# A change to a kernel

A Trainium2 kernel in Tile for eight cores. Each change is traced through the code before it is run; then its result is given, and at the end why.

## The inputs

From the reference program:

~~~python
kernel_name = 'mk_prb_d1_jaxref_r4_78d7f6'
_drawn_inputs = setup_float32
def setup_float32(seed: int=0):
    np.random.seed(seed)
    _w = jnp.asarray
    def _L0_attn_setup():
        import jax, jax.numpy as jnp
        import numpy as np
        D_MODEL = 256
        D_STATE = 16
        D_CONV = 4
        EXPAND = 2
        D_INNER = D_MODEL * EXPAND
        B_SZ = 2
        SEQ = 1024
        key = jax.random.key(0)
        ks = jax.random.split(key, 11)
        rn = lambda i, shape, scale=1.0: jax.random.normal(ks[i], shape, jnp.float32) * scale
        return {'x': rn(0, (B_SZ, SEQ, D_MODEL)), 'W_in': rn(1, (D_MODEL, D_INNER), D_MODEL ** (-0.5)), 'b_in': rn(2, (D_INNER,), 0.01), 'conv_w': rn(3, (D_INNER, 1, D_CONV), 0.1), 'conv_b': rn(4, (D_INNER,), 0.01), 'A': rn(5, (D_STATE, D_STATE), 0.1), 'Bp': rn(6, (D_STATE,)), 'Cp': rn(7, (D_STATE,)), 'Dp': rn(8, (1,)), 'W_out': rn(9, (D_INNER, D_MODEL), D_INNER ** (-0.5)), 'b_out': rn(10, (D_MODEL,), 0.01)}
    _L0_attn_in = _L0_attn_setup()
    def _L0_ffn_setup():
        import jax, jax.numpy as jnp
        import numpy as np
        NUM_HEADS = 16
        TOP_K = 2
        key = jax.random.key(0)
        ks = jax.random.split(key, 5)
        B, S, D, E = (4, 512, 256, 8)
        scale = 0.02
        return {'x': jax.random.normal(ks[0], (B, S, D), dtype=jnp.float32), 'W_qkv': jax.random.normal(ks[1], (D, 3 * D), dtype=jnp.float32) * scale, 'b_qkv': jnp.zeros((3 * D,), dtype=jnp.float32), 'W_gate': jax.random.normal(ks[2], (D, E), dtype=jnp.float32) * scale, 'b_gate': jnp.zeros((E,), dtype=jnp.float32), 'W_experts': jax.random.normal(ks[3], (E, D, D), dtype=jnp.float32) * scale, 'b_experts': jnp.zeros((E, D), dtype=jnp.float32)}
    _L0_ffn_in = _L0_ffn_setup()
    _d = {'L0_attn_x': _L0_attn_in['x'], 'L0_attn_W_in': _L0_attn_in['W_in'], 'L0_attn_b_in': _L0_attn_in['b_in'], 'L0_attn_conv_w': _L0_attn_in['conv_w'], 'L0_attn_conv_b': _L0_attn_in['conv_b'], 'L0_attn_A': _L0_attn_in['A'], 'L0_attn_Bp': _L0_attn_in['Bp'], 'L0_attn_Cp': _L0_attn_in['Cp'], 'L0_attn_Dp': _L0_attn_in['Dp'], 'L0_attn_W_out': _L0_attn_in['W_out'], 'L0_attn_b_out': _L0_attn_in['b_out'], 'L0_ffn_W_qkv': _L0_ffn_in['W_qkv'], 'L0_ffn_b_qkv': _L0_ffn_in['b_qkv'], 'L0_ffn_W_gate': _L0_ffn_in['W_gate'], 'L0_ffn_b_gate': _L0_ffn_in['b_gate'], 'L0_ffn_W_experts': _L0_ffn_in['W_experts'], 'L0_ffn_b_experts': _L0_ffn_in['b_experts']}
    _x0 = _d['L0_attn_x']
    _d['L0_attn_x'] = jax.random.normal(jax.random.fold_in(jax.random.key(0), 1), (8, 512, 256), dtype=_x0.dtype)
    del _x0
    return _d
def setup_float32(seed=0):
    import zlib
    import numpy as np
    out = dict(_drawn_inputs(seed))
    spreads = {'L0_ffn_b_qkv': (0.0, 0.1),
     'L0_ffn_b_gate': (0.0, 0.273),
     'L0_ffn_b_experts': (0.0, 0.361)}
    factors = {'L0_attn_b_in': 8.0, 'L0_attn_b_out': 6.082, 'L0_ffn_W_qkv': 4.433}
    for name, (base, spread) in spreads.items():
        noise = np.random.default_rng([zlib.crc32(name.encode()), seed]).standard_normal(out[name].shape)
        drawn = base * np.exp(spread * noise) if base else spread * noise
        out[name] = jnp.asarray(drawn.astype(out[name].dtype))
    for name, factor in factors.items():
        out[name] = (out[name] * factor).astype(out[name].dtype)
    return out
def setup_inputs():
    return {k: jnp.asarray(v).astype(jnp.bfloat16) for k, v in setup_float32(0).items()}
~~~

## The kernel

This version passes the check below. Lines that stand in the diff are not repeated here, as marked.

~~~python
import concourse.bass as bass
import concourse.tile as tile
from concourse import mybir
from concourse.libnrt import PhysicalAddress, get_dma_mask_from_physical, logical_to_physical_core_id
BF = mybir.dt.bfloat16
F32 = mybir.dt.float32
ALU = mybir.AluOpType
AF = mybir.ActivationFunctionType
# ... lines 9 to 15 stand in the diff
    nc = tc.nc
# ... lines 17 to 25 stand in the diff
            _gather(tc, nc, outs[0], o_sb, every)
def _gather(tc, nc, out, o_sb, every):
    ts = bass.ts
    with tc.collective(replica_groups=[list(range(8))], shared_outs=[e[:] for e in every], sems=4) as cc:
        for arm in tc.SwitchCoreId([ENG.Pool, ENG.SP], n=128):
            rank = arm.logical % 8
            base = arm.logical - rank
            dst = PhysicalAddress.from_phys(logical_to_physical_core_id(base))
            if rank == 0:
                cc.wait_entry_barrier(synchronizes=[e[:] for e in every])
                total = 0
                for r in range(1, 8):
                    m = get_dma_mask_from_physical(logical_to_physical_core_id(base + r), dst.phys)
                    total += bin(m).count("1")
                for s in range(4):
                    nc.sync.dma_start(out=out[0, ts(s, 128), :], in_=o_sb[s][:])
                    cc.wait_inc(cc.sems[s], total, acquire=[every[s][:]])
                    nc.sync.dma_start(out=out[1:8, ts(s, 128), :].rearrange("r p d -> p r d"), in_=every[s][:])
            else:
                mask = get_dma_mask_from_physical(int(arm) % 128, dst.phys)
                for s in range(4):
                    cc.remote_dma(every[s][:, rank - 1, :], o_sb[s][:], remote_sem=cc.sems[s],
                                  pid=dst.pnc, routing_id=dst.rid, dma_engine_mask=mask)
def _body(tc, nc, ins, cp, wp, ptp, scp, mmp):
    ts = bass.ts
    V, P, S, T = nc.vector, nc.gpsimd, nc.scalar, nc.tensor
    kp = nc.dram_tensor("kp_scratch", [1, 640], BF)
    cd = nc.dram_tensor("c_scratch", [32, 128], BF)
# ... lines 54 to 84 stand in the diff
    wg = cp.tile([128, 2, 8], BF, name="wg")
    P.dma_start(out=wg[:], in_=ins["L0_ffn_W_gate"][:, :].rearrange("(c p) n -> p c n", p=128))
    bg = cp.tile([128, 8], BF, name="bg")
    P.dma_start(out=bg[:], in_=ins["L0_ffn_b_gate"][:].unsqueeze(0).broadcast_to([128, 8]))
    ones_f = cp.tile([128, 4, 2], F32, name="ones_f")
    P.memset(ones_f[:], 1.0)
    blk = cp.tile([128, 4, 2], F32, name="blk")
    P.affine_select(out=blk[:], in_=ones_f[:], pattern=[[-32, 4], [-16, 2]], base=0, channel_multiplier=1,
                    compare_op=ALU.is_ge, fill=0.0)
    P.affine_select(out=blk[:], in_=blk[:], pattern=[[32, 4], [16, 2]], base=15, channel_multiplier=-1,
# ... lines 95 to 111 stand in the diff
    nc.sync.dma_start(out=cb_bf[:, :, 0], in_=ins["L0_attn_conv_b"][:].rearrange("(c p) -> p c", p=128))
# ... lines 113 to 126 stand in the diff
    xn = cp.tile([128, 4, 256], BF, name="xn")
    xnT = cp.tile([128, 2, 512], BF, name="xnT")
    for h in range(2):
        for s in (2 * h, 2 * h + 1):
            V.bn_stats(out=st6[:, s, :], in_=x_sb[:, s, :])
# ... lines 132 to 271 stand in the diff
        nc.sync.dma_start(out=cd[:, :], in_=csb[:])
# ... lines 273 to 437 stand in the diff
~~~

## The check

Each version is built for the chip and then run in the instruction-level simulator with its race detector on. The run must end, and the outputs must be finite and agree with the reference within bounds. A version can fail by a data race, a semaphore race, a deadlock, NaN or inf, wrong values, a read of memory that it has not written, or a refusal by the build. The simulator fills memory that was never written with NaN and refuses most reads of bytes that still belong to an earlier tile. Tile gives a tile its slot at its first write; tiles of one tag take their slots in the order in which the code first writes them, while other ready work may be reordered; a deadlock over slots is found when the kernel is built.

## Change 1, to the kernel above

~~~diff
--- before.py
+++ after.py
@@ -9,7 +9,6 @@
 AX = mybir.AxisListType
 ENG = mybir.EngineType
 ALL = ("core_a", "core_b", "hbm")
-CONV_PE = (0, 1)
 def input_shard_spec():
     return {"L0_attn_x": (ALL, None, None)}
 def kernel(tc: tile.TileContext, ins: dict, outs: list) -> None:
@@ -17,9 +16,9 @@
     with (
         tc.sbuf_pool(name="const", bufs=1) as cp,
         tc.sbuf_pool(name="work", bufs=2) as wp,
-        tc.sbuf_pool(name="pt", bufs=6) as ptp,
-        tc.psum_pool(name="sc", bufs=3) as scp,
-        tc.psum_pool(name="mm", bufs=2) as mmp,
+        tc.sbuf_pool(name="pt", bufs=14) as ptp,
+        tc.psum_pool(name="sc", bufs=5) as scp,
+        tc.psum_pool(name="mm", bufs=1) as mmp,
     ):
         with tc.manual_schedule(engines={ENG.PE, ENG.Activation, ENG.DVE, ENG.Pool, ENG.SP}):
             o_sb, every = _body(tc, nc, ins, cp, wp, ptp, scp, mmp)
@@ -54,31 +53,31 @@
     x = ins["L0_attn_x"]
     x_sb = cp.tile([128, 4, 256], BF, name="x_sb")
     xv = x[0, :, :].rearrange("(s p) d -> p s d", p=128)
-    nc.sync.dma_start(out=x_sb[:, 0, :], in_=xv[:, 0, :])
-    nc.scalar.dma_start(out=x_sb[:, 1, :], in_=xv[:, 1, :])
-    nc.sync.dma_start(out=x_sb[:, 2, :], in_=xv[:, 2, :])
-    nc.scalar.dma_start(out=x_sb[:, 3, :], in_=xv[:, 3, :])
+    nc.sync.dma_start(out=x_sb[:, 0:2, :], in_=xv[:, 0:2, :])
+    nc.scalar.dma_start(out=x_sb[:, 2:4, :], in_=xv[:, 2:4, :])
+    a_bf = cp.tile([16, 32], BF, name="a_bf")
+    A = ins["L0_attn_A"]
+    nc.scalar.dma_start(out=a_bf[:, 0:16], in_=A[:, :])
+    nc.scalar.dma_start(out=a_bf[:, 16:32], in_=A[:, :].rearrange("i j -> j i"))
     wqkv = cp.tile([128, 2, 768], BF, name="wqkv")
     wv = ins["L0_ffn_W_qkv"][:, :].rearrange("(c p) n -> p c n", p=128)
-    P.dma_start(out=wqkv[:], in_=wv)
+    nc.sync.dma_start(out=wqkv[:, :, 0:512], in_=wv[:, :, 0:512])
     bq_bf = cp.tile([128, 6], BF, name="bq_bf")
     nc.sync.dma_start(out=bq_bf[:], in_=ins["L0_ffn_b_qkv"][:].rearrange("(c p) -> p c", p=128))
-    a_bf = cp.tile([16, 32], BF, name="a_bf")
-    A = ins["L0_attn_A"]
-    nc.sync.dma_start(out=a_bf[:, 0:16], in_=A[:, :])
-    nc.sync.dma_start(out=a_bf[:, 16:32], in_=A[:, :].rearrange("i j -> j i"))
     bc_bf = cp.tile([16, 2], BF, name="bc_bf")
     nc.sync.dma_start(out=bc_bf[:, 0:1], in_=ins["L0_attn_Bp"][:].unsqueeze(1))
     nc.sync.dma_start(out=bc_bf[:, 1:2], in_=ins["L0_attn_Cp"][:].unsqueeze(1))
-    d_bf = cp.tile([1, 1], BF, name="d_bf")
-    nc.sync.dma_start(out=d_bf[:], in_=ins["L0_attn_Dp"][:].unsqueeze(1))
+    nc.sync.dma_start(out=wqkv[:, :, 512:768], in_=wv[:, :, 512:768])
     wones = cp.tile([128, 512], BF, name="wones")
     V.memset(wones[:], 1.0)
     ones = wones[:, 0:128]
+    dum = cp.tile([128, 1], F32, name="dum")
+    V.memset(dum[:], 0.0)
+    zk = cp.tile([1, 128], BF, name="zk")
+    V.memset(zk[:], 0.0)
     eps = cp.tile([128, 1], F32, name="eps")
     V.memset(eps[:], 1e-5)
-    zk = cp.tile([1, 128], BF, name="zk")
-    V.memset(zk[:], 0.0)
+    S.activation(out=dum[:], in_=dum[:], func=AF.Sqrt)
     ident = cp.tile([128, 128], BF, name="ident")
     P.affine_select(out=ident[:], in_=ones, pattern=[[-1, 128]], base=0, channel_multiplier=1,
                     compare_op=ALU.is_equal, fill=0.0)
@@ -95,17 +94,14 @@
                     compare_op=ALU.is_ge, fill=0.0)
     vext = cp.tile([128, 4, 16, 17], BF, name="vext")
     P.memset(vext[:, :, :, 16:17], 1.0)
-    jrev = cp.tile([128, 128], BF, name="jrev")
-    P.affine_select(out=jrev[:], in_=ones, pattern=[[1, 128]], base=-127, channel_multiplier=1,
-                    compare_op=ALU.is_equal, fill=0.0)
-    upad = cp.tile([128, 4, 520], BF, name="upad")
-    P.memset(upad[:, :, 0:8], 0.0)
-    brow = cp.tile([128, 256], BF, name="brow")
-    cT = cp.tile([128, 512], BF, name="cT")
-    P.memset(brow[:], 0.0)
-    P.memset(cT[:], 0.0)
-    P.memset(cT[0:32, :], 1.0)
+    S0 = cp.tile([16, 32], F32, name="S0")
+    X = cp.tile([16, 16], F32, name="Xall")
+    Y = cp.tile([16, 32], F32, name="Yall")
+    P.tensor_copy(out=X[:, 0:1], in_=bc_bf[:, 0:1])
+    P.tensor_copy(out=Y[:, 0:1], in_=bc_bf[:, 1:2])
     nc.sync.dma_start(out=kp[0:1, 0:128], in_=zk[:])
+    d_bf = cp.tile([1, 1], BF, name="d_bf")
+    nc.sync.dma_start(out=d_bf[:], in_=ins["L0_attn_Dp"][:].unsqueeze(1))
     cw_bf = cp.tile([128, 4, 4], BF, name="cw_bf")
     nc.sync.dma_start(out=cw_bf[:], in_=ins["L0_attn_conv_w"][:, 0, :].rearrange("(c p) j -> p c j", p=128))
     cb_bf = cp.tile([128, 4, 2], BF, name="cb_bf")
@@ -113,14 +109,38 @@
     nc.sync.dma_start(out=cb_bf[:, :, 1], in_=ins["L0_attn_b_in"][:].rearrange("(c p) -> p c", p=128))
     win = cp.tile([128, 2, 512], BF, name="win")
     nc.sync.dma_start(out=win[:], in_=ins["L0_attn_W_in"][:, :].rearrange("(c p) n -> p c n", p=128))
-    nc.sync.dma_start(out=brow[0:8, :], in_=ins["L0_ffn_b_experts"][:, :])
-    nc.sync.dma_start(out=brow[8:9, :], in_=ins["L0_attn_b_out"][:].unsqueeze(0))
-    nc.sync.dma_start(out=brow[9:10, :], in_=ins["L0_ffn_b_qkv"][512:768].unsqueeze(0))
     wex = cp.tile([128, 8, 2, 256], BF, name="wex")
+    for e2 in range(2):
+        nc.sync.dma_start(out=wex[:, ts(e2, 4), :, :],
+                          in_=ins["L0_ffn_W_experts"][ts(e2, 4), :, :].rearrange("e (c p) n -> p e c n", p=128))
     wout = cp.tile([128, 4, 256], BF, name="wout")
-    warm = mmp.tile([128, 512], F32, name="warm", tag="mm")
-    for i in range(9):
-        T.matmul(warm[:], lhsT=ones, rhs=wones[:], start=True, stop=True)
+    def general(shape, dt=F32, tag="gen"):
+        return mmp.tile(shape, dt, name=tag, tag=tag)
+    warm = general([128, 512], tag="acc")
+    def dummy(n):
+        for _ in range(n):
+            T.matmul(warm[:, 0:256], lhsT=ones, rhs=wones[:, 0:256], start=True, stop=True)
+    st = {"S": S0}
+    def chain(step, copy=None):
+        copy = copy or V.tensor_copy
+        small = general([16, 64])
+        sc_ = st["S"]
+        PW, PT = sc_[:, 0:16], sc_[:, 16:32]
+        if step < 8:
+            T.matmul(small[:, 0:16], lhsT=PT, rhs=PW, start=True, stop=True)
+            T.matmul(small[:, 16:32], lhsT=PW, rhs=PT, start=True, stop=True)
+        n = 2 ** step if step < 4 else 2 ** (step - 4)
+        if step < 4:
+            T.matmul(small[:, 32:32 + n], lhsT=PT, rhs=X[:, 0:n], start=True, stop=True)
+        else:
+            T.matmul(small[:, 32:32 + n], lhsT=PW, rhs=Y[:, 0:n], start=True, stop=True)
+        if step < 8:
+            s2 = cp.tile([16, 32], F32, name=f"S{step + 1}")
+            copy(out=s2[:], in_=small[:, 0:32])
+            st["S"] = s2
+        dst = X if step < 4 else Y
+        copy(out=dst[:, n:2 * n], in_=small[:, 32:32 + n])
+    dummy(18)
     st6 = cp.tile([128, 4, 6], F32, name="st6")
     mv = cp.tile([128, 4, 2], F32, name="mv")
     rstd = cp.tile([128, 4], F32, name="rstd")
@@ -132,140 +152,132 @@
         for s in (2 * h, 2 * h + 1):
             V.bn_aggr(out=mv[:, s, :], in_=st6[:, s, :])
         S.activation(out=rstd[:, ts(h, 2)], in_=mv[:, ts(h, 2), 1], func=AF.Sqrt, bias=eps[:])
-    bq = cp.tile([128, 6], F32, name="bq")
+    S.activation(out=dum[:], in_=dum[:], func=AF.Exp)
+    S.activation(out=S0[:], in_=a_bf[:], func=AF.Tanh)
     for h in range(2):
         V.reciprocal(out=rstd[:, ts(h, 2)], in_=rstd[:, ts(h, 2)])
         for s in (2 * h, 2 * h + 1):
             V.tensor_scalar(out=xn[:, s, :], in0=x_sb[:, s, :], scalar1=mv[:, s, 0:1], scalar2=rstd[:, s:s + 1],
                             op0=ALU.subtract, op1=ALU.mult)
     for h in range(2):
-        tp = mmp.tile([128, 2, 2, 128], BF, name="tp", tag="mm")
+        tp = scp.tile([128, 2, 2, 128], BF, name="tp", tag="sc")
         for si in range(2):
             for c in range(2):
                 T.transpose(out=tp[:, c, si, :], in_=xn[:, h * 2 + si, ts(c, 128)], identity=ident[:])
+        dummy(2 - h)
         V.tensor_copy(out=xnT[:, :, ts(h, 256)], in_=tp[:].rearrange("p c s t -> p c (s t)"))
     mk = cp.tile([128, 2], F32, name="mk")
+    bq = cp.tile([128, 6], F32, name="bq")
     V.tensor_reduce(out=mk[:], in_=blk[:].rearrange("p g e -> p e g"), axis=AX.X, op=ALU.add)
     V.tensor_copy(out=bq[:], in_=bq_bf[:])
     qT = [cp.tile([128, 512], BF, name=f"qT{m}") for m in range(2)]
     kT = [[cp.tile([128, 512], BF, name=f"kT{m}{e}") for e in range(2)] for m in range(2)]
-    for m in range(2):
-        ps = scp.tile([128, 2, 512], F32, name="qk", tag="sc")
-        for w in (1, 0):
-            for c in range(2):
-                T.matmul(ps[:, w, :], lhsT=wqkv[:, c, w * 256 + m * 128:w * 256 + (m + 1) * 128],
-                         rhs=xnT[:, c, :], start=(c == 0), stop=(c == 1))
-        for e in range(2):
-            V.tensor_scalar(out=kT[m][e][:], in0=ps[:, 1, :], scalar1=bq[:, 2 + m:3 + m],
-                            scalar2=mk[:, e:e + 1], op0=ALU.add, op1=ALU.mult)
-            if e == 0:
-                if m == 0:
-                    S.activation(out=qT[m][:], in_=ps[:, 0, :], func=AF.Identity, bias=bq[:, 0:1])
-                else:
-                    V.tensor_scalar(out=qT[m][:], in0=ps[:, 0, :], scalar1=bq[:, 1:2], scalar2=None, op0=ALU.add)
+    qk_ps = {}
+    def qk_mm(m):
+        ps = qk_ps[m] = (general([128, 512], tag=("gen", "acc")[m]), general([128, 512], tag=("moe", "gen")[m]))
+        for h in range(2):
+            for w in (1, 0):
+                for c in range(2):
+                    T.matmul(ps[w][:, ts(h, 256)], lhsT=wqkv[:, c, w * 256 + m * 128:w * 256 + (m + 1) * 128],
+                             rhs=xnT[:, c, ts(h, 256)], start=(c == 0), stop=(c == 1))
+    def k_evac(m, e):
+        V.tensor_scalar(out=kT[m][e][:], in0=qk_ps[m][1][:], scalar1=bq[:, 2 + m:3 + m],
+                        scalar2=mk[:, e:e + 1], op0=ALU.add, op1=ALU.mult)
     t_att = cp.tile([128, 4, 256], F32, name="t_att")
     pts = {}
     def batch(k):
         s, m, e = k // 4, (k // 2) % 2, k % 2
-        units = [scp.tile([128, 2, 4, 128], F32, name="s_ps", tag="sc") for _ in range(2)]
+        units = [scp.tile([128, 4, 128], F32, name="s_ps", tag="sc") for _ in range(4)]
         for kt in range(4):
             for r in range(4):
-                T.matmul(units[r // 2][:, r % 2, kt, :], lhsT=kT[m][e][32 * r:32 * r + 32, ts(kt, 128)],
+                T.matmul(units[r][:, kt, :], lhsT=kT[m][e][32 * r:32 * r + 32, ts(kt, 128)],
                          rhs=qT[m][32 * r:32 * r + 32, ts(s, 128)], start=True, stop=True)
-        for u in range(2):
-            pt = ptp.tile([128, 2, 4, 128], BF, name="pt")
-            S.activation(out=pt[:], in_=units[u][:], func=AF.Exp, scale=0.25)
-            pts[2 * k + u] = pt
+        for r in range(4):
+            pt = ptp.tile([128, 4, 128], BF, name="pt")
+            S.activation(out=pt[:], in_=units[r][:], func=AF.Exp, scale=0.25)
+            pts[4 * k + r] = pt
     def pv(i):
         s, m = i // 2, i % 2
-        acc = mmp.tile([128, 8, 17], F32, name="acc", tag="mm")
+        acc = general([128, 8, 17], tag="acc")
         for e in range(2):
-            for u in range(2):
-                pt = pts.pop(4 * i + 2 * e + u)
-                for b in range(2):
-                    hl = (2 * u + b) * 2 + e
-                    for kt in range(4):
-                        T.matmul(acc[:, hl, :], lhsT=pt[:, b, kt, :], rhs=vext[:, kt, m * 8 + hl, :],
-                                 start=(kt == 0), stop=(kt == 3))
+            for r in range(4):
+                pt = pts.pop(8 * i + 4 * e + r)
+                hl = 2 * r + e
+                for kt in range(4):
+                    T.matmul(acc[:, hl, :], lhsT=pt[:, kt, :], rhs=vext[:, kt, m * 8 + hl, :],
+                             start=(kt == 0), stop=(kt == 3))
         rc = wp.tile([128, 8], F32, name="rc")
         V.reciprocal(out=rc[:], in_=acc[:, :, 16])
         V.tensor_tensor(out=t_att[:, s, ts(m, 128)].rearrange("p (h d) -> p h d", d=16),
                         in0=acc[:, :, 0:16], in1=rc[:].unsqueeze(2).to_broadcast([128, 8, 16]), op=ALU.mult)
     tasks = []
-    def task(cost):
+    def task(cost, slot=0):
         def deco(f):
-            tasks.append((cost, f))
+            tasks.append((cost, slot, f))
             return f
         return deco
-    for s2 in range(2):
-        @task(0.55)
-        def _(s2=s2):
-            ps = mmp.tile([128, 2, 256], F32, name="vps", tag="mm")
-            for si in range(2):
-                for c in range(2):
-                    T.matmul(ps[:, si, :], lhsT=xnT[:, c, ts(s2 * 2 + si, 128)], rhs=wqkv[:, c, 512:768],
-                             start=(c == 0), stop=(c == 1))
-            V.tensor_copy(out=vext[:, 2 * s2:2 * s2 + 2, :, 0:16],
-                          in_=ps[:].rearrange("p s (h d) -> p s h d", d=16))
+    qk_mm(0)
+    S.activation(out=qT[0][:], in_=qk_ps[0][0][:], func=AF.Identity, bias=bq[:, 0:1])
+    k_evac(0, 0)
+    k_evac(0, 1)
+    chain(0)
+    batch(0)
     cbc = cp.tile([128, 8, 512], BF, name="cbc")
     xc = [[cp.tile([128, 2, 256], BF, name=f"xc{h}{e}") for e in range(8)] for h in range(2)]
     g = cp.tile([128, 4, 8], F32, name="g")
     gm = cp.tile([128, 4, 8], F32, name="gm")
+    gi = cp.tile([128, 4, 8], mybir.dt.uint32, name="gi")
+    gf = cp.tile([128, 4, 2], F32, name="gf")
     ge = cp.tile([128, 4, 8], F32, name="ge")
+    sel = cp.tile([128, 4, 2, 8], F32, name="sel")
     gs = cp.tile([128, 4], F32, name="gs")
-    thr = cp.tile([128, 4], F32, name="thr")
     cmb = cp.tile([128, 8, 4], BF, name="cmb")
-    @task(0.3)
+    io_i = cp.tile([128, 8], mybir.dt.int32, name="io_i")
+    io_f = cp.tile([128, 8], F32, name="io_f")
+    P.iota(io_i[:], pattern=[[1, 8]], base=0, channel_multiplier=0)
+    P.tensor_copy(out=io_f[:], in_=io_i[:])
+    lg_ps = general([128, 4, 8], tag="moe")
+    lg = lg_ps[:]
+    for s in range(4):
+        for c in range(2):
+            T.matmul(lg[:, s, :], lhsT=xnT[:, c, ts(s, 128)], rhs=wg[:, c, :], start=(c == 0), stop=(c == 1))
+    V.tensor_tensor(out=g[:], in0=lg, in1=bg[:].unsqueeze(1).to_broadcast([128, 4, 8]), op=ALU.add)
+    for s in range(4):
+        V.max(out=gm[:, s, :], in_=g[:, s, :])
+    V.tensor_tensor(out=ge[:], in0=g[:], in1=gm[:, :, 0:1].to_broadcast([128, 4, 8]), op=ALU.subtract)
+    S.activation(out=ge[:], in_=ge[:], func=AF.Exp)
+    for s in range(4):
+        V.max_index(out=gi[:, s, :], in_max=gm[:, s, :], in_values=g[:, s, :])
+    qk_mm(1)
+    V.tensor_scalar(out=qT[1][:], in0=qk_ps[1][0][:], scalar1=bq[:, 1:2], scalar2=None, op0=ALU.add)
+    k_evac(1, 0)
+    V.tensor_copy(out=gf[:], in_=gi[:, :, 0:2])
+    V.tensor_tensor(out=sel[:], in0=gf[:].unsqueeze(3).to_broadcast([128, 4, 2, 8]),
+                    in1=io_f[:].unsqueeze(1).unsqueeze(1).to_broadcast([128, 4, 2, 8]), op=ALU.is_equal)
+    V.tensor_reduce(out=gs[:], in_=ge[:], axis=AX.X, op=ALU.add)
+    V.reciprocal(out=gs[:], in_=gs[:])
+    V.tensor_tensor(out=ge[:], in0=ge[:], in1=gs[:].unsqueeze(2).to_broadcast([128, 4, 8]), op=ALU.mult)
+    V.tensor_tensor(out=sel[:, :, 0, :], in0=sel[:, :, 0, :], in1=sel[:, :, 1, :], op=ALU.add)
+    V.tensor_tensor(out=cmb[:].rearrange("p e s -> p s e"), in0=ge[:], in1=sel[:, :, 0, :], op=ALU.mult)
+    k_evac(1, 1)
+    brow = cp.tile([128, 256], BF, name="brow")
+    cT = cp.tile([128, 512], BF, name="cT")
+    upad = cp.tile([128, 4, 520], BF, name="upad")
+    P.memset(upad[:, :, 0:8], 0.0)
+    P.memset(brow[:], 0.0)
+    P.memset(cT[:], 0.0)
+    P.memset(cT[0:32, :], 1.0)
+    jrev = cp.tile([128, 128], BF, name="jrev")
+    P.affine_select(out=jrev[:], in_=ones, pattern=[[1, 128]], base=-127, channel_multiplier=1,
+                    compare_op=ALU.is_equal, fill=0.0)
+    nc.sync.dma_start(out=brow[0:8, :], in_=ins["L0_ffn_b_experts"][:, :])
+    nc.sync.dma_start(out=brow[8:9, :], in_=ins["L0_attn_b_out"][:].unsqueeze(0))
+    nc.sync.dma_start(out=brow[9:10, :], in_=ins["L0_ffn_b_qkv"][512:768].unsqueeze(0))
+    cw = cp.tile([128, 4, 4], F32, name="cw")
+    cb = cp.tile([128, 4, 2], F32, name="cb")
+    @task(0.15, 1)
     def _():
-        lg = mmp.tile([128, 4, 8], F32, name="lg", tag="mm")
-        for s in range(4):
-            for c in range(2):
-                T.matmul(lg[:, s, :], lhsT=xnT[:, c, ts(s, 128)], rhs=wg[:, c, :], start=(c == 0), stop=(c == 1))
-        V.tensor_tensor(out=g[:], in0=lg[:], in1=bg[:].unsqueeze(1).to_broadcast([128, 4, 8]), op=ALU.add)
-        for s in range(4):
-            V.max(out=gm[:, s, :], in_=g[:, s, :])
-        V.tensor_tensor(out=g[:], in0=g[:], in1=gm[:, :, 0:1].to_broadcast([128, 4, 8]), op=ALU.subtract)
-        V.tensor_tensor(out=thr[:], in0=gm[:, :, 1], in1=gm[:, :, 0], op=ALU.subtract)
-        S.activation(out=ge[:], in_=g[:], func=AF.Exp)
-    st = {}
-    @task(0.1)
-    def _():
-        S.activation(out=S0[:], in_=a_bf[:], func=AF.Tanh)
-        V.tensor_copy(out=X[:, 0:1], in_=bc_bf[:, 0:1])
-        V.tensor_copy(out=Y[:, 0:1], in_=bc_bf[:, 1:2])
-    S0 = cp.tile([16, 32], F32, name="S0")
-    X = cp.tile([16, 16], F32, name="Xall")
-    Y = cp.tile([16, 32], F32, name="Yall")
-    st["S"] = S0
-    def chain(step):
-        sc_ = st["S"]
-        ps = mmp.tile([16, 64], F32, name="kps", tag="mm")
-        PW, PT = sc_[:, 0:16], sc_[:, 16:32]
-        if step < 8:
-            T.matmul(ps[:, 0:16], lhsT=PT, rhs=PW, start=True, stop=True)
-            T.matmul(ps[:, 16:32], lhsT=PW, rhs=PT, start=True, stop=True)
-        n = 2 ** step if step < 4 else 2 ** (step - 4)
-        if step < 4:
-            T.matmul(ps[:, 32:32 + n], lhsT=PT, rhs=X[:, 0:n], start=True, stop=True)
-        else:
-            T.matmul(ps[:, 32:32 + n], lhsT=PW, rhs=Y[:, 0:n], start=True, stop=True)
-        if step < 8:
-            s2 = cp.tile([16, 32], F32, name=f"S{step + 1}")
-            V.tensor_copy(out=s2[:], in_=ps[:, 0:32])
-            st["S"] = s2
-        dst = X if step < 4 else Y
-        V.tensor_copy(out=dst[:, n:2 * n], in_=ps[:, 32:32 + n])
-    task(0.4)(lambda: chain(0))
-    task(0.4)(lambda: chain(1))
-    @task(0.2)
-    def _():
-        V.tensor_reduce(out=gs[:], in_=ge[:], axis=AX.X, op=ALU.add)
-        V.tensor_tensor(out=g[:], in0=g[:], in1=thr[:].unsqueeze(2).to_broadcast([128, 4, 8]), op=ALU.is_ge)
-        V.reciprocal(out=gs[:], in_=gs[:])
-        V.tensor_tensor(out=ge[:], in0=ge[:], in1=g[:], op=ALU.mult)
-        V.tensor_tensor(out=cmb[:].rearrange("p e s -> p s e"), in0=ge[:],
-                        in1=gs[:].unsqueeze(2).to_broadcast([128, 4, 8]), op=ALU.mult)
-        cps = mmp.tile([32, 128], BF, name="cps", tag="mm")
+        cps = general([32, 128], BF, tag="moe")
         T.transpose(out=cps[:], in_=cmb[:].rearrange("p e s -> p (e s)"), identity=ident[:])
         csb = cp.tile([32, 128], BF, name="csb")
         V.tensor_copy(out=csb[:], in_=cps[:])
@@ -273,165 +285,157 @@
         nc.sync.dma_start(out=cbc[:].rearrange("p e t -> p (e t)"),
                           in_=cd[:, :].rearrange("r t -> (r t)").unsqueeze(0).broadcast_to([128, 4096]))
         nc.sync.dma_start(out=cT[0:8, :], in_=cd[:, :].rearrange("(e s) t -> e (s t)", e=8))
-        for e2 in range(2):
-            nc.sync.dma_start(out=wex[:, ts(e2, 4), :, :],
-                              in_=ins["L0_ffn_W_experts"][ts(e2, 4), :, :].rearrange("e (c p) n -> p e c n", p=128))
         nc.sync.dma_start(out=wout[:], in_=ins["L0_attn_W_out"][:, :].rearrange("(c p) n -> p c n", p=128))
-    for step in range(2, 9):
-        task(0.4)(lambda step=step: chain(step))
+        V.tensor_copy(out=cw[:], in_=cw_bf[:])
+        V.tensor_copy(out=cb[:], in_=cb_bf[:])
+    def v_task(s2):
+        ps = general([128, 2, 256])
+        for si in range(2):
+            for c in range(2):
+                T.matmul(ps[:, si, :], lhsT=xnT[:, c, ts(s2 * 2 + si, 128)], rhs=wqkv[:, c, 512:768],
+                         start=(c == 0), stop=(c == 1))
+        V.tensor_copy(out=vext[:, 2 * s2:2 * s2 + 2, :, 0:16], in_=ps[:].rearrange("p s (h d) -> p s h d", d=16))
+    yc = {}
+    vc = [cp.tile([128, 512], BF, name=f"vc{c}") for c in range(4)]
+    vn = cp.tile([128, 4, 512], BF, name="vn")
+    def u_task(c):
+        ps = general([128, 512])
+        for k in range(2):
+            T.matmul(ps[:], lhsT=win[:, k, ts(c, 128)], rhs=xnT[:, k, :], start=(k == 0), stop=(k == 1))
+        V.tensor_scalar(out=upad[:, c, 8:520], in0=ps[:], scalar1=cb[:, c, 1:2], scalar2=None, op0=ALU.add)
+    def conv(c, eng, steps):
+        if 0 in steps:
+            yc[c] = wp.tile([128, 512], F32, name="yconv" if eng is V else "yconvp")
+        y = yc[c]
+        if 0 in steps:
+            eng.tensor_scalar(out=y[:], in0=upad[:, c, 5:517], scalar1=cw[:, c, 0:1], scalar2=cb[:, c, 0:1],
+                              op0=ALU.mult, op1=ALU.add)
+        for j in range(1, 4):
+            if j not in steps:
+                continue
+            eng.scalar_tensor_tensor(out=y[:] if j < 3 else vc[c][:], in0=upad[:, c, 5 + j:517 + j],
+                                   scalar=cw[:, c, j:j + 1], in1=y[:], op0=ALU.mult, op1=ALU.add)
+    def tr_task(c):
+        ps = general([128, 4, 128], BF)
+        for a in range(4):
+            T.transpose(out=ps[:, a, :], in_=vc[c][:, ts(a, 128)], identity=ident[:])
+        V.tensor_copy(out=vn[:, :, ts(c, 128)], in_=ps[:])
     G = cp.tile([128, 512], BF, name="G")
-    kc = cp.tile([128, 512], F32, name="kc")
-    kcb = cp.tile([128, 512], BF, name="kcb")
-    zT = [cp.tile([128, 512], BF, name=f"zT{c}") for c in range(2)]
-    cw = cp.tile([128, 4, 4], F32, name="cw")
-    cb = cp.tile([128, 4, 2], F32, name="cb")
-    dg = {}
-    cbk = {}
-    @task(0.3)
-    def _():
-        kps = mmp.tile([32, 16], F32, name="kfin", tag="mm")
-        T.matmul(kps[:], lhsT=Y[:], rhs=X[:], start=True, stop=True)
+    def kfin():
+        small = general([32, 16])
+        T.matmul(small[:], lhsT=Y[:], rhs=X[:], start=True, stop=True)
         kf = cp.tile([32, 16], F32, name="kf")
-        V.tensor_copy(out=kf[:], in_=kps[:])
-        V.tensor_tensor(out=kf[0:1, 0:1], in0=kf[0:1, 0:1], in1=d_bf[:], op=ALU.add)
+        V.tensor_copy(out=kf[:], in_=small[:])
+        P.tensor_tensor(out=kf[0:1, 0:1], in0=kf[0:1, 0:1], in1=d_bf[:], op=ALU.add)
         kb = cp.tile([32, 16], BF, name="kb")
-        V.tensor_scalar(out=kb[:], in0=kf[:], scalar1=0.5, scalar2=None, op0=ALU.mult)
+        P.tensor_scalar(out=kb[:], in0=kf[:], scalar1=0.5, scalar2=1.0, op0=ALU.mult, op1=ALU.mult)
         nc.sync.dma_start(out=kp[0:1, 128:640].rearrange("a (j i) -> (a j) i", i=16), in_=kb[:])
         hk = cp.tile([128, 512], BF, name="hk")
         src = kp[0:1, 0:512]
         nc.sync.dma_start(out=hk[:], in_=bass.AP(tensor=src.tensor, offset=1, ap=[[1, 128], [1, 512]]))
         st["hk"] = hk
-        V.tensor_copy(out=cw[:], in_=cw_bf[:])
-        V.tensor_copy(out=cb[:], in_=cb_bf[:])
-        for c in CONV_PE:
-            dg[c] = cp.tile([128, 5, 128], BF, name=f"dg{c}")
-            for j in range(5):
-                sc = cw[:, c, j:j + 1] if j < 4 else cb[:, c, 0:1]
-                V.tensor_scalar(out=dg[c][:, j, :], in0=ident[:], scalar1=sc, scalar2=None, op0=ALU.mult)
+    def g_task():
+        gps = general([128, 512])
+        T.matmul(gps[:], lhsT=jrev[:], rhs=st["hk"][:], start=True, stop=True)
+        V.tensor_copy(out=G[:], in_=gps[:])
+    yT = [cp.tile([128, 512], BF, name=f"yT{c}") for c in range(4)]
+    def z_task(c):
+        ps = general([128, 512])
+        for a in range(4):
+            T.matmul(ps[:, 128 * a:512], lhsT=vn[:, a, ts(c, 128)], rhs=G[:, 0:512 - 128 * a],
+                     start=(a == 0), stop=(a == 3), skip_group_check=True)
+        th = wp.tile([128, 512], F32, name="th")
+        S.activation(out=th[:], in_=ps[:], func=AF.Tanh)
+        V.scalar_tensor_tensor(out=yT[c][:], in0=th[:], scalar=1.0, in1=ps[:], op0=ALU.add, op1=ALU.mult)
+    base = [cp.tile([128, 256], F32, name=f"base{s}") for s in range(4)]
     def moe_mul(h, e, eng):
         eng.tensor_tensor(out=xc[h][e][:], in0=xnT[:, :, ts(h, 256)],
                           in1=cbc[:, e, ts(h, 256)].unsqueeze(1).to_broadcast([128, 2, 256]), op=ALU.mult)
-    base = [cp.tile([128, 2, 256], F32, name=f"base{h}") for h in range(2)]
     mo = {}
-    def moe_mm(h, si, part):
-        s = 2 * h + si
-        if si == 0 and part == 0:
-            mo[h] = mmp.tile([128, 2, 256], F32, name="moe", tag="mm")
-        ps = mo[h]
+    def moe_mm(s, part, last):
         if part == 0:
-            T.matmul(ps[:, si, :], lhsT=ident[:], rhs=x_sb[:, s, :], start=True, stop=False)
-            T.matmul(ps[:, si, :], lhsT=cT[:, ts(s, 128)], rhs=brow[:], start=False, stop=False)
+            mo[s] = general([128, 256], tag="moe")
+        half = mo[s][:]
+        h, si = s // 2, s % 2
+        if part == 0:
+            T.matmul(half, lhsT=cT[:, ts(s, 128)], rhs=brow[:], start=True, stop=False, skip_group_check=True)
         for e in range(4 * part, 4 * part + 4):
             for c in range(2):
-                T.matmul(ps[:, si, :], lhsT=xc[h][e][:, c, ts(si, 128)], rhs=wex[:, e, c, :], start=False,
-                         stop=(e == 7 and c == 1))
-        if si == 1 and part == 1:
-            V.tensor_copy(out=base[h][:], in_=ps[:])
-    @task(0.0)
-    def _():
-        for e in range(8):
-            moe_mul(0, e, V)
-        for e in range(8):
-            moe_mul(1, e, P)
-    for si in range(2):
-        for part in range(2):
-            task(1.2)(lambda si=si, part=part: moe_mm(0, si, part))
-    @task(0.25)
-    def _():
-        gps = mmp.tile([128, 512], F32, name="gps", tag="mm")
-        T.matmul(gps[:], lhsT=jrev[:], rhs=st["hk"][:], start=True, stop=True)
-        V.tensor_copy(out=G[:], in_=gps[:])
-    for c in range(3):
-        @task(0.7)
-        def _(c=c):
-            ps = mmp.tile([128, 512], F32, name="zps", tag="mm")
-            for a in range(4):
-                lhsT = ones if c == 2 else xn[:, a, ts(c, 128)]
-                T.matmul(ps[:, 128 * a:512], lhsT=lhsT, rhs=G[:, 0:512 - 128 * a], start=(a == 0), stop=(a == 3),
-                         skip_group_check=True)
-            if c == 2:
-                V.tensor_copy(out=kc[:], in_=ps[:])
-                V.tensor_copy(out=kcb[:], in_=kc[:])
-                for cc_ in range(4):
-                    if cc_ not in CONV_PE:
-                        cbk[cc_] = cp.tile([128, 512], F32, name=f"cbk{cc_}")
-                        P.tensor_scalar(out=cbk[cc_][:], in0=kc[:], scalar1=cb[:, cc_, 0:1], scalar2=1.0,
-                                        op0=ALU.mult, op1=ALU.mult)
-            else:
-                V.tensor_copy(out=zT[c][:], in_=ps[:])
-    yT = [cp.tile([128, 512], BF, name=f"yT{c}") for c in range(4)]
-    yv = {}
-    def u_task(c):
-        ps = mmp.tile([128, 512], F32, name="ups", tag="mm")
-        for k in range(2):
-            T.matmul(ps[:], lhsT=win[:, k, ts(c, 128)], rhs=zT[k][:], start=(k == 0), stop=(k == 1))
-        V.scalar_tensor_tensor(out=upad[:, c, 8:520], in0=kc[:], scalar=cb[:, c, 1:2], in1=ps[:],
-                               op0=ALU.mult, op1=ALU.add)
-    def conv_pe(c):
-        ps = mmp.tile([128, 512], F32, name="yps", tag="mm")
-        for j in range(4):
-            T.matmul(ps[:], lhsT=dg[c][:, j, :], rhs=upad[:, c, 5 + j:517 + j], start=(j == 0), stop=False)
-        T.matmul(ps[:], lhsT=dg[c][:, 4, :], rhs=kcb[:], start=False, stop=True)
-        yv[c] = ps
-    def conv_dve(c, j0, j1):
-        if j0 == 0:
-            yv[c] = wp.tile([128, 512], F32, name="ydve")
-        y = yv[c]
-        for j in range(j0, j1):
-            V.scalar_tensor_tensor(out=y[:], in0=upad[:, c, 5 + j:517 + j], scalar=cw[:, c, j:j + 1],
-                                   in1=cbk[c][:] if j == 0 else y[:], op0=ALU.mult, op1=ALU.add)
-    def silu(c):
-        th = wp.tile([128, 512], F32, name="th")
-        S.activation(out=th[:], in_=yv[c][:], func=AF.Tanh)
-        V.scalar_tensor_tensor(out=yT[c][:], in0=th[:], scalar=1.0, in1=yv[c][:], op0=ALU.add, op1=ALU.mult)
-    dve_c = [c for c in range(4) if c not in CONV_PE]
-    for c in dve_c:
-        task(0.55)(lambda c=c: u_task(c))
-    for c, d in zip(CONV_PE, dve_c):
-        task(0.55)(lambda c=c: u_task(c))
-        task(0.3)(lambda d=d: conv_dve(d, 0, 2))
-        task(1.3)(lambda c=c: conv_pe(c))
-        task(0.2)(lambda c=c: silu(c))
-        task(0.3)(lambda d=d: conv_dve(d, 2, 4))
-        task(0.2)(lambda d=d: silu(d))
-    for si in range(2):
-        for part in range(2):
-            task(1.2)(lambda si=si, part=part: moe_mm(1, si, part))
+                T.matmul(half, lhsT=xc[h][e][:, c, ts(si, 128)], rhs=wex[:, e, c, :], start=False,
+                         stop=(last and e == 7 and c == 1), skip_group_check=True)
+        if last and part == 1:
+            V.tensor_tensor(out=base[s][:], in0=half, in1=x_sb[:, s, :], op=ALU.add)
+    def wout_mm(s, accumulate):
+        half = (mo[s] if accumulate else general([128, 256], tag="moe"))[:]
+        for c in range(4):
+            T.matmul(half, lhsT=yT[c][:, ts(s, 128)], rhs=wout[:, c, :], start=(c == 0 and not accumulate),
+                     stop=(c == 3), skip_group_check=True)
+        V.tensor_tensor(out=base[s][:], in0=half, in1=x_sb[:, s, :] if accumulate else base[s][:], op=ALU.add)
     o_sb = [cp.tile([128, 256], BF, name=f"o_sb{s}") for s in range(4)]
     every = [cp.tile([128, 7, 256], BF, name=f"every{s}") for s in range(4)]
-    wsum = [cp.tile([128, 2, 256], F32, name=f"wsum{h}") for h in range(2)]
-    def wout_task(h):
-        ps = mmp.tile([128, 2, 256], F32, name="wops", tag="mm")
-        for si in range(2):
-            for c in range(4):
-                T.matmul(ps[:, si, :], lhsT=yT[c][:, ts(2 * h + si, 128)], rhs=wout[:, c, :], start=(c == 0), stop=(c == 3))
-        V.tensor_tensor(out=base[h][:], in0=base[h][:], in1=ps[:], op=ALU.add)
-    for h in range(2):
-        task(1.1)(lambda h=h: wout_task(h))
     def final(s):
-        V.tensor_tensor(out=o_sb[s][:], in0=t_att[:, s, :], in1=base[s // 2][:, s % 2, :], op=ALU.add)
-    batch(0)
+        V.tensor_tensor(out=o_sb[s][:], in0=t_att[:, s, :], in1=base[s][:], op=ALU.add)
+    task(0.2, 1)(lambda: chain(1))
+    task(0.55, 1)(lambda: v_task(0))
+    task(0.2, 1)(lambda: chain(2))
+    task(0.55, 1)(lambda: u_task(0))
+    task(0.2, 1)(lambda: conv(0, P, (0, 1, 2, 3)))
+    task(0.2, 2)(lambda: chain(3))
+    task(0.55, 2)(lambda: v_task(1))
+    task(0.2, 2)(lambda: chain(4))
+    task(0.55, 2)(lambda: u_task(1))
+    task(0.2, 2)(lambda: conv(1, P, (0, 1, 2, 3)))
+    task(0.2, 2)(lambda: chain(5))
+    task(0.55, 3)(lambda: u_task(2))
+    task(0.2, 3)(lambda: chain(6))
+    task(0.2, 3)(lambda: conv(2, V, (0, 1)))
+    task(0.2, 3)(lambda: chain(7))
+    task(0.2, 3)(lambda: conv(2, V, (2, 3)))
+    task(0.2, 4)(lambda: chain(8))
+    task(0.55, 4)(lambda: u_task(3))
+    task(0.2, 4)(lambda: conv(3, V, (0,)))
+    task(0.2, 4)(lambda: kfin())
+    task(0.2, 4)(lambda: conv(3, V, (1, 2, 3)))
+    task(0.3, 5)(lambda: tr_task(2))
+    def muls(h, es, eng):
+        for e in es:
+            moe_mul(h, e, eng)
+    task(0.0, 5)(lambda: muls(0, range(0, 4), V))
+    task(0.0, 6)(lambda: muls(0, range(4, 8), V))
+    task(0.3, 6)(lambda: tr_task(3))
+    task(0.3, 6)(lambda: tr_task(0))
+    task(1.2, 6)(lambda: moe_mm(0, 0, True))
+    task(0.3, 7)(lambda: tr_task(1))
+    task(0.3, 7)(lambda: g_task())
+    task(1.1, 7)(lambda: moe_mm(0, 1, True))
+    task(0.0, 8)(lambda: (muls(1, range(0, 4), P), muls(1, range(4, 8), V)))
+    task(0.7, 8)(lambda: z_task(2))
+    task(1.2, 8)(lambda: moe_mm(1, 0, True))
+    task(0.7, 9)(lambda: z_task(3))
+    task(1.1, 9)(lambda: moe_mm(1, 1, True))
+    task(0.7, 10)(lambda: z_task(0))
+    task(1.2, 10)(lambda: moe_mm(2, 0, False))
+    task(0.7, 11)(lambda: z_task(1))
+    task(1.1, 11)(lambda: moe_mm(2, 1, False))
+    task(0.5, 12)(lambda: wout_mm(2, True))
+    task(0.5, 12)(lambda: wout_mm(0, False))
+    task(0.5, 13)(lambda: wout_mm(1, False))
+    task(0.0, 13)(lambda: (final(0), final(1)))
+    task(1.2, 13)(lambda: moe_mm(3, 0, False))
+    task(1.1, 14)(lambda: moe_mm(3, 1, False))
+    task(0.5, 15)(lambda: wout_mm(3, True))
     run = 0
-    for i in range(3):
-        tasks[run][1]()
-        run += 1
     done_pv = 0
+    tasks.sort(key=lambda t: t[1])
     for k in range(1, 16):
         batch(k)
-        budget = 1.0
         if k >= 3 and k % 2 == 1:
             pv(done_pv)
             done_pv += 1
-            budget = 0.3
-        while run < len(tasks) and budget > 0:
-            budget -= tasks[run][0]
-            tasks[run][1]()
+        while run < len(tasks) and tasks[run][1] <= k:
+            tasks[run][2]()
             run += 1
-    while run < len(tasks):
-        tasks[run][1]()
-        run += 1
-    for s in range(3):
-        final(s)
+    final(2)
     pv(done_pv)
     final(3)
     return o_sb, every
~~~

### Trace

1. Hunks, in order.
 - `CONV_PE` goes. Pools: `pt` 6 to 14 buffers, `sc` 3 to 5, `mm` 2 to 1.
 - Loads: `x_sb` in two DMAs, `wqkv` in two column pieces on SP, `a_bf` on the ACT queue; new `dum`.
 - `jrev`, `upad`, `brow`, `cT` move later; `S0`, `X`, `Y` move earlier, `X` and `Y` seeded by Pool. `wex` loads earlier.
 - `general` has tags `gen`, `acc`, `moe`; `warm` sits in `acc`; `chain` uses `gen`.
 - `tp` goes to tag `sc`; Q and K go to `gen`/`moe`, then `acc`/`gen`.
 - `batch` uses four one-bank units and four `pt` tiles; `pv` takes eight.
 - The gate uses `max_index`, `gi`, `gf`, `sel`, `io_f`.
 - Conv now precedes the state-space filter: `u_task`, `conv`, `tr_task`, `z_task`. MoE runs per 128-row block, with residual and W_out added there.
 - Tasks carry slots and are sorted.

2. PSUM space. An `sc` unit is [128,4,128] F32, 2048 bytes, one bank; `tp` is 1024 bytes padded to a bank. Five `sc` banks plus one each for `gen`, `acc`, `moe` make 8. The largest `general` tiles ([128,512] and [128,2,256] F32) are 2048 bytes. The Trainium skill's PSUM page gives eight 2 KiB banks, so the sum is exactly full and fits.

3. SBUF. `pt` goes from 12 KiB to 14 KiB per partition. New `vc` 4, `vn` 4 and conv buffers of at most 8 KiB replace `cbk`, `dg`, `kc`, `zT`, `wsum`; `base` stays at 4. The large items (`xc` 16, `every` 14, `cbc` 8, `wex` 8 KiB) bring the total to roughly 120 KiB, far from the limit.

4. Does `pt` deadlock? Batches 0 to 3 write pt 0..15 before `pv(0)`, yet there are 14 slots. Exp 14 needs pt 0 released by `pv(0)`. PE reaches `pv(0)` after batch 3, whose last unit 15 reuses the bank of unit 10 and so needs only exp 10. Exp 0..13 run without any release. `pv(0)` begins with pt 0, and ACT continues. In the middle: before `pv(i)`, batch 2i+3 ends at unit 8i+15, needing exp 8i+10, whose slot was pt 8i-4, freed by `pv(i-1)`. At i=6, unit 63 needs exp 58 and pt 44, freed by `pv(5)`. No cycle forms.

5. The start of `sc`: two `tp` tiles take two banks, batch 0 three more, and its fourth unit waits for `tp` 0, which DVE has evacuated to `xnT` before Q/K can run.

6. Chains on one-slot tags.
 - `gen`: `qk_ps[0][0]` is freed by ACT's `qT[0]`; then `chain(0)` by its DVE copies; then `qk_ps[1][1]` by `k_evac(1, 1)`; then each task in turn.
 - Could `k_evac(1, 1)` wait on something PE does after `chain(1)`? On DVE it stands behind the gate, which needs ACT's exp of `ge`. That stands behind batch 0's four exps and needs only the `lg` matmuls. PE issued all of those before batch 1, so no loop exists.
 - `acc`: `warm`'s last write is `dummy(1)`, then `qk_ps[1][0]`, then each `pv`, freed by reciprocal and multiply.
 - `moe`: `qk_ps[0][1]`, `lg`, `cps`, `mo[0]`, `mo[1]`, `mo[2]`, W_out 0, W_out 1, `mo[3]`. Between `moe_mm(2, 1, False)` at slot 11 and `wout_mm(2, True)` at slot 12 no other `moe` tile is written. Likewise 13 to 15 for s=3.

7. Accumulation bits. `moe_mm` starts with `start=True` on the `cT` matmul; everything after has `start=False` in the same bank. `wout_mm` computes `start=(c == 0 and not accumulate)`, hence False when it adds. In `qk_mm` the second half's `start` clears bits for the bank, but the first half's group is closed and, by the PSUM page, data is kept. In `z_task`, a=0 covers all 512 columns before narrower adds. `batch` gives each row tile r its own unit, hence its own bank, which satisfies the row-tile rule.

8. Order of definitions and uses. Sorting is stable.
 - Slot 1 begins with the `cps` task, which also writes `cw` and `cb`; `u_task(0)` follows.
 - `chain(0)` runs inline, `chain(1..8)` at slots 1,1,2,2,2,3,3,4; `st["S"]` advances in order. Last trip: n=16 writes `Y[:, 16:32]` from `small[:, 32:48]`, inside 64.
 - `kfin` at slot 4 follows `chain(8)`; `g_task` at 7 finds `st["hk"]`.
 - `v_task` 0 and 1 are at slots 1 and 2, before `pv(0)` at k=3.
 - `muls(0)` at 5 and 6 precede `moe_mm(0, 0)`; `muls(1)` at 8 precede `moe_mm(2, 0)` at 10. z at 8 to 11 precede W_out at 12.
 - `final(0)`, `final(1)` at 13 need `pv(0..3)`, done by k=9; `final(2)` needs `pv(5)`, k=13; `pv(7)` runs before `final(3)`.

9. Is any byte read unwritten? `upad[:, c, 5:8]` is zeroed by `P.memset(upad[:, :, 0:8], 0.0)`, and 8:520 by `u_task`. The last tap reads 8:520. `brow` and `cT` are memset on Pool before their DMAs are traced, and SP's wait on Pool cannot loop, since Pool so far needs only early loads and DVE's memset of `wones`. `hk` reads kp elements 1..639, written as 0..127 and 128..639. `vn` is filled for all four c (slots 5, 6, 6, 7) before slot 8. `dum` is memset before Sqrt and stays 0.

10. Does the reordered mathematics agree? Before, the Toeplitz filter preceded W_in and conv, with biases carried through `kc`. All are linear and time-invariant with zero history, so filtering conv output with its bias inside gives the same value. `vn[:, a, ts(c, 128)]` has time on partitions and channels free, so `z_task` yields [channel, time] as `yT` needs. `kb` keeps the 0.5 that `(tanh+1)*z` uses. The residual formerly entered through an identity matmul and now once per block: in `moe_mm` for s=0,1, in `wout_mm` for s=2,3. No block gets it twice.

11. Gate. `g` is no longer overwritten, so `max_index` sees the values `gm` came from. `sel` compares `gf` with 0..7 and sums the two slots; `ge*1/gs*sel` equals the former masked softmax apart from exact ties. The operands are one partition dim and three free dims. `gm` and `g` are 8 wide.

12. Operands on Pool: `conv` on P reads `upad`, `cw`, `cb`, `yc`, all SBUF; `kfin`'s Pool operations read SBUF `kf`. No Pool instruction names PSUM. Whether Pool takes `scalar_tensor_tensor` the Trainium skill does not say; no printed line forbids it, and it stays the main unknown. In-place `y` stays on the same partitions, thus the same Q7 cores. With two conv buffers, a shared tag would at worst wait on finished convs.

13. Weighing. No cycle, unwritten read, bank overlap or value change was found. The riskiest new access is the accumulation into `mo[2]` and `mo[3]` across tasks on a one-buffer tag; `task(0.5, 12)(lambda: wout_mm(2, True))`, standing before `wout_mm(0, False)`, closes it. The forecast is a pass, with builder legality of the Pool conv as the remaining risk.

Verdict before the run: it passes the check (chance of passing: 83 in 100).

### Result

The version was refused by the build.

~~~text
ValueError: I-451: Engine Pool is invalid for TensorScalarPtr instruction. Must be DVE. A scalar_tensor_tensor runs only on the Vector engine (DVE), and the compiler refuses the program. Use nc.vector.scalar_tensor_tensor
~~~

## Trying a fix

The message says that a `scalar_tensor_tensor`, the TensorScalarPtr instruction, was put on Pool, where only DVE may run it. Step 12 left this open. The lines are in `conv`: the change issues taps 1 to 3 as `eng.scalar_tensor_tensor`, and the tasks `conv(0, P, (0, 1, 2, 3))` at slot 1 and `conv(1, P, (0, 1, 2, 3))` at slot 2 pass Pool as `eng`. The other calls of that operation are on `V`. A repair that keeps these taps on Pool has to form `upad * cw + y` there from operations it takes. The earlier kernel multiplied by a per-partition scalar with `P.tensor_scalar` and two-input `tensor_tensor` ran on Pool in `moe_mul`. Splitting each tap there keeps channels 0 and 1 on Pool, as the change intended; `V` for both would move that work to DVE.

~~~diff
--- before.py
+++ after.py
@@ -314,6 +314,12 @@
             if j not in steps:
                 continue
-            eng.scalar_tensor_tensor(out=y[:] if j < 3 else vc[c][:], in0=upad[:, c, 5 + j:517 + j],
-                                   scalar=cw[:, c, j:j + 1], in1=y[:], op0=ALU.mult, op1=ALU.add)
+            if eng is V:
+                V.scalar_tensor_tensor(out=y[:] if j < 3 else vc[c][:], in0=upad[:, c, 5 + j:517 + j],
+                                       scalar=cw[:, c, j:j + 1], in1=y[:], op0=ALU.mult, op1=ALU.add)
+            else:
+                tap = wp.tile([128, 512], F32, name="ytap")
+                P.tensor_scalar(out=tap[:], in0=upad[:, c, 5 + j:517 + j], scalar1=cw[:, c, j:j + 1],
+                                scalar2=1.0, op0=ALU.mult, op1=ALU.mult)
+                P.tensor_tensor(out=y[:] if j < 3 else vc[c][:], in0=tap[:], in1=y[:], op=ALU.add)
     def tr_task(c):
         ps = general([128, 4, 128], BF)
~~~

No `scalar_tensor_tensor` is left on Pool, and the product stays F32 until the add, so the values hold. The tag `ytap` adds two buffers of 2 KiB per partition, 4 KiB beside roughly 120 KiB. Each `tap` is read by the next Pool operation, so its slot is freed without another engine and no cycle arises. The risk is a second fault that the early refusal hid, such as the Pool operations in `kfin` or a later race; a pass is likelier. Chance of passing: 83 in 100.

The patched version passed the check.

The patched version passed, which confirms that the operation on Pool was the only fault that this check finds here, though the version was not run on a chip. The patch cures the fault: the same product and sum are formed by operations that Pool accepts, with channel blocks 0 and 1 still on Pool. It gives up the fused tap there, using two instructions and a temporary tile. Naming `V` in the two tasks would also mend it, untested.

## Why change 1 failed

The deciding rule is one of engine legality and comes from the build's own message: a `scalar_tensor_tensor`, here a fused multiply and add over two tensors with a per-partition scalar, belongs to the Vector engine alone. Before the change these lines were protected by being written for that engine by name: `conv_dve`, `silu` and the old `u_task` all called it through `V.`. The new `conv` takes the engine as an argument and removed that protection.

On a chip. The build refuses this version, so no program exists and nothing reaches a chip.

The trace in hindsight. Step 12 went wrong. It came to the deciding call and took having found no rule against it for legality; step 13 then named it only as "the remaining risk" and forecast a pass. The printed code gave a warning: every removed `scalar_tensor_tensor` was written with `V.`, while the removed Pool compute work was `P.tensor_scalar`, `P.tensor_tensor` by way of `moe_mul`, memsets and selects. The change was thus the first printed place to put this instruction on Pool, six times, and its legality had to be known before a pass could be forecast.

Step 9 is false on one point: `dum` does not stay 0. `S.activation(out=dum[:], in_=dum[:], func=AF.Exp)` follows the Sqrt and writes exp(0), which is 1. No printed line reads `dum` after that, so the slip is harmless.

To carry over. When a change hands an engine as a parameter to a helper, list every instruction the helper issues on it and check each against that engine's legal set; `scalar_tensor_tensor` is for the Vector engine only.
